# A change to a kernel

A Trainium2 kernel in raw Bass. Each change is traced through the code before it is run; then its result is given, and at the end why.

## The inputs

The reference program's inputs, by name, type and shape:

~~~text
x: float32 [12500, 16]
src: int32 [400000]
dst: int32 [400000]
edge_type_8: int32 [400000]
L0_gnn_edge_emb: float32 [8, 256]
L0_gnn_w_ih: float32 [48, 16]
L0_gnn_w_hh: float32 [48, 16]
L0_gnn_b_ih: float32 [48]
L0_gnn_b_hh: float32 [48]
L1_gnn_W1: float32 [64, 32]
L1_gnn_b1: float32 [64]
L1_gnn_W2: float32 [16, 64]
L1_gnn_b2: float32 [16]
~~~

## The kernel

This version passes the check below. Parts that the changes do not touch are left out, as marked.

~~~python
import concourse.bass as bass
from concourse import mybir
from contextlib import ExitStack
f32 = mybir.dt.float32
bf16 = mybir.dt.bfloat16
i32 = mybir.dt.int32
ALU = mybir.AluOpType
ACT = mybir.ActivationFunctionType
AX = mybir.AxisListType
P = 128
N = 12500
E = 400000
D = 16
TYPES = 8
HID = 64
TILES = 25
GROUPS = E // (P * TILES)
CH = 4
CHUNKS = -(-TILES // CH)
LO = 128
HI = -(-N // LO)
NP = 125
NJ = N // NP
TRASH = LO * HI
ROWS = TRASH + P
REPL = 5
ZC = NJ * (D + 1)
WIN = 128
HALVES = ((0, 3 * CH), (3 * CH, TILES))
LISTS = 128
EPL = E // LISTS
SLOTS = TILES * P
QUADS = 4
KT = LISTS // QUADS
ITERS = TILES * QUADS
CAP = 64
BUCKETS = HI
SENT = 255
FAR = 30000.0
def merge_exchange(n):
# ... lines 41 to 43 left out
    while p > 0:
        q, r, d = 1 << (t - 1), 0, p
        while True:
            steps.append((d, [i for i in range(n - d) if i & p == r]))
            if q == p:
# ... lines 49 to 68 left out
def view(t, pattern, *more):
    a, st, c, n = pattern
    return bass.AP(tensor=t[:, :].tensor, offset=a, ap=[[t.shape[1], P], [st, c], [1, n]] + [list(m) for m in more])
def edge_network(nc, x, src, dst, etype, edge_emb, w_ih, w_hh, b_ih, b_hh, W1, b1, W2, b2, out):
    ctx = ExitStack()
    def sb(name, shape, dt):
        return ctx.enter_context(nc.sbuf_tensor(name, shape, dt))
    def sem(name):
        return ctx.enter_context(nc.semaphore(name))
    acc_a = [nc.dram_tensor(f"acc_a{r}", [ROWS, D], f32).ap() for r in range(REPL)]
    acc_b = [nc.dram_tensor(f"acc_b{r}", [ROWS, D], f32).ap() for r in range(REPL)]
    win_a = nc.dram_tensor("win_a", [N, D + 1], f32).ap()
    win_e = nc.dram_tensor("win_e", [N, D], f32).ap()
    win_o = nc.dram_tensor("win_o", [N, D], f32).ap()
    src_d = nc.dram_tensor("src_d", [TRASH, D], f32).ap()
    zd = nc.dram_tensor("zd", [LISTS * SLOTS, 3 * D], bf16).ap()
    sd = nc.dram_tensor("sd", [LISTS * SLOTS], f32).ap()
    deg_d = nc.dram_tensor("deg_d", [TRASH], f32).ap()
    table = nc.dram_tensor("table", [N, 2 * D], f32).ap()
    ytab = nc.dram_tensor("ytab", [N * TYPES, D], f32).ap()
    with ctx:
        banks = [ctx.enter_context(nc.psum_tensor(f"bank{i}", [P, 512], f32)) for i in range(8)]
# ... lines 91 to 100 left out
        spread2I = sb("spread2I", [1, 1], i32)
        M1 = sb("M1", [2 * D, P], f32)
        M1r = sb("M1r", [P, P], f32)
        b1c = sb("b1c", [P, 1], f32)
        b2c = sb("b2c", [P, 1], f32)
        W2bd = sb("W2bd", [P, 2 * D], f32)
        W2p = sb("W2p", [P, QUADS, P], f32)
        b2r = sb("b2r", [P, 2 * D], f32)
        deg = sb("deg", [P, HI], f32)
        dis = sb("dis", [NP, NJ], f32)
        x1 = sb("x1", [NP, NJ * D], f32)
        sortK = sb("sortK", [P, SLOTS], f32)
        cnt = sb("cnt", [P, BUCKETS], f32)
        thr = sb("thr", [P, BUCKETS], f32)
        boff = sb("boff", [P, BUCKETS], f32)
        runF = sb("runF", [P, BUCKETS + 1], f32)
        runD = sb("runD", [P, BUCKETS], f32)
        runI = sb("runI", [P, BUCKETS + 2], i32)
        slot0 = sb("slot0", [P, 1], f32)
        baseC = sb("baseC", [P, 1], f32)
# ... lines 121 to 124 left out
        with ExitStack() as ph:
            def sbW(name, shape, dt):
                return ph.enter_context(nc.sbuf_tensor(name, shape, dt))
            with nc.sbuf_tensor("B_keyI", [P, SLOTS], i32) as wkeyI:
                pass
            wW = sbW("B_W", [P, 2, KT, P], bf16)
            with nc.sbuf_tensor("B_xwin", [P, LISTS, 2 * D], f32) as wxwin, nc.sbuf_tensor("B_xres", [P, KT, 2 * D], f32) as wxres:
                pass
            wOH = sbW("B_OH", [P, 2, CAP // 2, P], bf16)
            wZr = sbW("B_Zr", [P, 2, CAP, 3 * D], bf16)
            wsrcL = sbW("B_srcL", [P, ITERS + 2, KT], i32)
            wrelL = sbW("B_relL", [P, ITERS + 1, KT], bf16)
            wrelc = sbW("B_relc", [P, 2, KT], f32)
            wXPD = sbW("B_XPD", [P, LISTS, 3, 2 * D], bf16)
            wWinB = sbW("B_WinB", [P, LISTS, D], f32)
            wixg = sbW("B_ixg", [P, 2, KT], i32)
            wGB = sbW("B_GB", [P, 2, KT, 2 * D], f32)
            wXX = sbW("B_XX", [P, KT, 2, D], f32)
            wXTw = sbW("B_XTw", [P, 2, KT, 2, D], f32)
            wxxT = sbW("B_xxT", [P, 2, 512], f32)
            wHs = sbW("B_H", [P, 2, 512], f32)
            wVs = sbW("B_V", [P, 2, 512], f32)
            wWT = sbW("B_WT", [P, KT, P], bf16)
            wPR = sbW("B_PR", [P, 2, KT, 2, D], f32)
            wdot = sbW("B_dot", [P, 2, KT, 2], f32)
            wdot2 = sbW("B_dot2", [P, KT, 2], f32)
            wco = sbW("B_co", [P, KT, 2], f32)
            wXU = sbW("B_XU", [P, KT, 2, D], f32)
            wzz = sbW("B_zz", [P, 2, KT, D], f32)
            wres = sbW("B_res", [P, 2, KT, D], f32)
            wZp = sbW("B_Zp", [P, 2, 2, KT, 3, D], bf16)
            wSR = sbW("B_SR", [P, 2, CAP], f32)
            wrelS = sbW("B_relS", [P, 2, CAP], f32)
            wixr = sbW("B_ixr", [P, 2], i32)
            wSRC = sbW("B_SRC", [P, BUCKETS, D], f32)
        sel_i = sb("sel_i", [4 * TILES, 1], i32)
        sel = sb("sel", [4 * TILES, 2, TILES, P], bf16)
        baseB = sb("baseB", [P, GROUPS + 1], f32)
        baseI = sb("baseI", [1, GROUPS + 2], i32)
        srcI = sb("srcI", [P, GROUPS + 2, TILES], i32)
        dstI = sb("dstI", [P, GROUPS + 2, TILES], i32)
# ... lines 166 to 174 left out
        ACCS = 16 * (2 * REPL + 4)
# ... lines 176 to 178 left out
        def hold(eng, semaphore, value):
            eng.wait_ge(semaphore, value)
            eng.sem_inc(gate, 1)
        s_red, s_tp, s_col, s_row = (sem("s_" + k) for k in ("red", "tp", "col", "row"))
        zeros = ctx.enter_context(nc.sbuf_tensor("zeros", [P, ZC], f32))
        with nc.sbuf_tensor("ends", [P, 2, GROUPS], f32) as ends, nc.sbuf_tensor("end_col", [GROUPS, 4], f32) as end_col, \
                nc.sbuf_tensor("diag", [GROUPS, 2, GROUPS], f32) as diag, nc.sbuf_tensor("onesF", [GROUPS, P], f32) as onesF, \
                nc.sbuf_tensor("pick", [4 * TILES, 2, 2, TILES], f32) as pick, nc.sbuf_tensor("pick_i", [4 * TILES, TILES], i32) as pick_i, \
                nc.sbuf_tensor("row", [4 * TILES, 1], f32) as row, nc.Block() as block:
# ... lines 188 to 203 left out
            def _(act):
                n = 0
                act.wait_ge(s_wzero, 1)
                with nc.allow_non_contiguous_dma(reason="small transposed weights"):
                    for d, s in (
# ... lines 209 to 218 left out
                        (M1[D:2 * D, HID:P], W1[:, 0:D].rearrange("k c -> c k")),
                        (b1c[0:HID, :], b1.rearrange("(k o) -> k o", o=1)),
                        (b1c[HID:P, :], b1.rearrange("(k o) -> k o", o=1)),
                        (W2bd[0:HID, 0:D], W2.rearrange("d k -> k d")),
# ... lines 223 to 231 left out
            def _(pool):
                nc.gpsimd.iota(iota_i[:, :], pattern=[[1, P]], base=0, channel_multiplier=0)
                nc.gpsimd.iota(lane_i[:, :], pattern=[[1, 1]], base=0, channel_multiplier=1)
                nc.gpsimd.iota(sel_i[:, :], pattern=[[1, 1]], base=0, channel_multiplier=1)
                nc.gpsimd.iota(pick_i[:, :], pattern=[[1, TILES]], base=0, channel_multiplier=0)
                nc.gpsimd.memset(srcI[:, GROUPS:GROUPS + 2, :], 0)
                nc.gpsimd.memset(baseI[:, :], 0)
                nc.gpsimd.memset(dstI[:, GROUPS:GROUPS + 2, :], 0).then_inc(s_iota, 1)
            @block.tensor
            def _(pe):
                pe.wait_ge(s_red, 1)
                nc.tensor.transpose(banks[0][0:GROUPS, 0:P], ends[:, 0, :], identF[:, :])
                nc.tensor.transpose(banks[0][0:GROUPS, P:2 * P], ends[:, 1, :], identF[:, :]).then_inc(s_tp, 1)
                pe.wait_ge(s_col, 1)
                nc.tensor.matmul(banks[1][:, 0:GROUPS], onesF[:, :], diag[:, 0, :], start=True, stop=True)
                nc.tensor.matmul(banks[1][:, P:P + GROUPS], onesF[:, :], diag[:, 1, :], start=True, stop=True).then_inc(s_row, 1)
            @block.vector
            def _(dve):
                nc.vector.memset(wg[:, :], 0.0)
                nc.vector.memset(W2bd[:, :], 0.0).then_inc(s_wzero, 1)
                nc.vector.memset(zeros[:, :], 0.0).then_inc(s_zero, 1)
                nc.vector.memset(deg[:, :], 0.0)
# ... lines 254 to 303 left out
        def chunk(c):
            return CH * c, min(CH * c + CH, TILES)
        def split3(dve, parts, z, r):
            nc.vector.tensor_copy(parts(0), z)
            dve.drain()
            nc.vector.tensor_tensor(r, z, parts(0), ALU.subtract)
            dve.drain()
            nc.vector.tensor_copy(parts(1), r)
            dve.drain()
            nc.vector.tensor_tensor(r, r, parts(1), ALU.subtract)
            dve.drain()
            return nc.vector.tensor_copy(parts(2), r)
# ... lines 316 to 333 left out
        def flag(eng):
            return eng.value_load(spreadI[0:1, 0:1], min_val=0, max_val=1)
        def flag2(eng):
            return eng.value_load(spread2I[0:1, 0:1], min_val=0, max_val=1)
        def group(t, g):
            return t[:, bass.ds(g, 1), :].rearrange("p o j -> p (o j)")
        def prime(pool, accs, scat):
            for r in range(REPL):
                pool.dma_start(accs[r][TRASH:ROWS, :], zeros[:, 0:D]).then_inc(scat[r], 16)
        with ExitStack() as ph:
            def sbA(name, shape, dt):
                return ph.enter_context(nc.sbuf_tensor(name, shape, dt))
            with ExitStack() as pg:
                def sbG(name, shape, dt):
                    return pg.enter_context(nc.sbuf_tensor(name, shape, dt))
                ixs = sbG("A_ixs", [P, TILES], i32)
                ixd = sbG("A_ixd", [P, TILES], i32)
                GA = sbG("A_GA", [P, TILES, D], f32)
                XW = sbG("A_XW", [P, TILES, D], f32)
                xT = sbG("A_xT", [D, 2, 512], f32)
                HLi = sbG("A_HLi", [P, 4, TILES], i32)
                HL = sbG("A_HL", [P, 4, TILES], bf16)
                HLT = sbG("A_HLT", [4 * TILES, P], bf16)
# ... lines 357 to 360 left out
                LOH = sbG("A_LOH", [P, 2, TILES, LO], bf16)
                HIH = sbG("A_HIH", [P, 2, TILES, HI], bf16)
                Dm = sbG("A_Dm", [P, TILES, P], bf16)
                DR = sbG("A_DR", [P, TILES, P], bf16)
                fm = sbG("A_fm", [P, TILES], f32)
                t1 = sbG("A_t1", [P, TILES], f32)
                MK = sbG("A_MK", [P, TILES, TYPES], f32)
                YM = sbG("A_YM", [P, 2, CH, TYPES, D], f32)
                msg = sbG("A_msg", [P, TILES, D], f32)
                res = sbG("A_res", [P, TILES, D], f32)
                MP = sbG("A_MP", [P, 3, TILES, D], bf16)
                MZ = sbG("A_MZ", [P, TILES, D], f32)
            ixw = sbA("A_ixw", [P, TILES], i32)
            GW = sbA("A_GW", [P, TILES, D], f32)
# ... lines 375 to 378 left out
            LOW = sbA("A_LOW", [P, TILES, LO], bf16)
            HIW = sbA("A_HIW", [P, TILES, HI], bf16)
            rew = sbA("A_rew", [P, TILES, D], f32)
            W = sbA("A_W", [P, TILES, WIN], bf16)
# ... lines 383 to 401 left out
            PER = TILES // REPL
# ... lines 403 to 410 left out
            with nc.Block() as block:
                def gather(pool, g):
                    hold(pool, s["ixs"], g + 1)
                    hold(pool, s["xw"], g + 1)
                    for j in range(TILES):
                        nc.gpsimd.indirect_dma_start(out=GA[:, j, :], out_offset=None, in_=x, in_offset=bass.IndirectOffsetOnAxis(ap=ixs[:, j:j + 1], axis=0)).then_inc(s["gath"], 16)
                def scatter(pool, g):
                    hold(pool, s["mz"], g + 2)
                    hold(pool, s["ixd"], g + 1)
                    for j in range(TILES):
                        hold(pool, sc[j % REPL], 16 * (1 + PER * g + j // REPL))
                        nc.gpsimd.indirect_dma_start(out=acc_a[j % REPL], out_offset=bass.IndirectOffsetOnAxis(ap=ixd[:, j:j + 1], axis=0), in_=MZ[:, j, :], in_offset=None, compute_op=ALU.add).then_inc(sc[j % REPL], 16)
                def general_pool(pool):
                    pool.wait_ge(s_acc, ACCS)
                    prime(pool, acc_a, sc)
                    gather(pool, 0)
                    gather(pool, 1)
                    with pool.Fori(0, GROUPS - 2) as g:
                        scatter(pool, g)
                        gather(pool, g + 2)
                    scatter(pool, GROUPS - 2)
                    scatter(pool, GROUPS - 1)
                    for r in range(REPL):
                        pool.wait_ge(sc[r], 16 * (1 + PER * GROUPS))
# ... lines 435 to 553 left out
                NB = NJ // CH
                iotaP = banks[0][:, 0:P]
                def window_pool(pool):
                    hold(pool, f["ytab0"], 16 * ((NB + 1) // 2))
                    hold(pool, f["ytab1"], 16 * (NB // 2))
                    with pool.Fori(0, GROUPS) as g:
                        for h, (a, b) in enumerate(HALVES):
                            hold(pool, f[f"ixs{h}"], g + 1)
                            hold(pool, f[f"free{h}"], g + 1)
                            for j in range(a, b):
                                nc.gpsimd.indirect_dma_start(out=GW[:, j, :], out_offset=None, in_=ytab, in_offset=bass.IndirectOffsetOnAxis(ap=ixw[:, j:j + 1], axis=0)).then_inc(f[f"gath{h}"], 16)
# ... lines 565 to 581 left out
                    def next_rows(g):
                        for h, (a, b) in enumerate(HALVES):
                            act.wait_ge(f[f"gath{h}"], 16 * (b - a) * (g + 1))
                            nc.scalar.copy(ixw[:, a:b], keys[:, bass.ds(g + 1, 1), a:b].rearrange("p o j -> p (o j)")).then_inc(f[f"ixs{h}"], 1)
# ... lines 586 to 631 left out
                SORT = merge_exchange(EPL)
                def window_dve(dve):
                    def counts(g):
                        nc.vector.tensor_scalar(loI[:, :], group(srcI, g), LO - 1, None, ALU.bitwise_and)
                        nc.vector.tensor_copy(idw[:, :], group(srcI, g))
                        dve.drain()
                        nc.vector.tensor_copy(low[:, :], loI[:, :])
                        nc.vector.tensor_tensor(hiw[:, :], idw[:, :], loI[:, :], ALU.subtract)
                        dve.drain()
                        nc.vector.tensor_scalar(hiw[:, :], hiw[:, :], 1.0 / LO, None, ALU.mult)
                        dve.drain()
                        nc.vector.tensor_tensor(LOW[:, :, :], iotaP.unsqueeze(1).to_broadcast([P, TILES, LO]), low[:, :].unsqueeze(2).to_broadcast([P, TILES, LO]), ALU.is_equal)
                        nc.vector.tensor_tensor(HIW[:, :, :], iotaP[:, 0:HI].unsqueeze(1).to_broadcast([P, TILES, HI]), hiw[:, :].unsqueeze(2).to_broadcast([P, TILES, HI]), ALU.is_equal)
                        dve.drain().then_inc(s["onehot"], 1)
                    def places(g):
                        nc.vector.tensor_scalar(rel[:, :], group(dstI, g), baseB[:, bass.ds(g, 1)], None, ALU.subtract)
                        dve.drain()
                        nc.vector.tensor_tensor(W[:, :, :], iotaP.unsqueeze(1).to_broadcast([P, TILES, WIN]), rel[:, :].unsqueeze(2).to_broadcast([P, TILES, WIN]), ALU.is_equal).then_inc(f["w"], 1)
                    def messages(g, h):
                        a, b = HALVES[h]
                        hold(dve, f[f"gath{h}"], 16 * (b - a) * (g + 1))
                        nc.vector.tensor_copy(MPw[:, a:b, 0, 0:D], GW[:, a:b, :])
                        dve.drain()
                        nc.vector.tensor_tensor(rew[:, a:b, :], GW[:, a:b, :], MPw[:, a:b, 0, 0:D], ALU.subtract).then_inc(f[f"free{h}"], 1)
                        dve.drain()
                        nc.vector.tensor_copy(MPw[:, a:b, 1, 0:D], rew[:, a:b, :])
                        dve.drain()
                        nc.vector.tensor_tensor(rew[:, a:b, :], rew[:, a:b, :], MPw[:, a:b, 1, 0:D], ALU.subtract)
                        dve.drain()
                        nc.vector.tensor_copy(MPw[:, a:b, 2, 0:D], rew[:, a:b, :]).then_inc(f[f"parts{h}"], 1)
                    def degrees(g):
                        hold(dve, s["hist"], g + 1)
                        nc.vector.tensor_tensor(deg[:, :], deg[:, :], Hp[:, 0:HI], ALU.add).then_inc(s["deg"], 1)
                    def sums(g):
                        hold(dve, f["zw"], g + 1)
                        nc.vector.tensor_reduce(Rp[:, :], Zp[:, 0:3 * (D + 1)].rearrange("p (i m) -> p m i", i=3), AX.X, ALU.add).then_inc(f["wread"], 1)
                        dve.drain()
                        hold(dve, f["wload"], 16 * (g + 1))
                        nc.vector.tensor_tensor(Rw[:, :], Rp[:, :], win[:, :], ALU.add).then_inc(f["wnew"], 1)
                    def sort_step(k):
                        a, b = (sortK, sort2) if k % 2 == 0 else (sort2, sortK)
                        d, first = SORT[k]
                        for pat in patterns(first):
                            up = (pat[0] + d,) + pat[1:]
                            nc.vector.tensor_reduce(view(b, pat), view(a, pat, (d, 2)), AX.X, ALU.min)
                            nc.vector.tensor_reduce(view(b, up), view(a, pat, (d, 2)), AX.X, ALU.max)
                        pairs = set(first) | {i + d for i in first}
                        for pat in patterns([i for i in range(EPL) if i not in pairs]):
                            nc.vector.tensor_copy(view(b, pat), view(a, pat))
                        dve.drain()
# ... lines 682 to 739 left out
                def _(pool):
                    spread = flag(pool)
                    with pool.If(spread < 1):
                        window_pool(pool)
                    with pool.Else():
                        general_pool(pool)
                @block.vector
                def _(dve):
                    spread = flag(dve)
                    with dve.If(spread < 1):
                        window_dve(dve)
                    with dve.Else():
                        general_dve(dve)
                @block.scalar
                def _(act):
                    spread = flag(act)
                    with act.If(spread < 1):
                        window_act(act)
                    with act.Else():
                        general_act(act)
                @block.tensor
                def _(pe):
                    spread = flag(pe)
                    with pe.If(spread < 1):
                        window_pe(pe)
                    with pe.Else():
                        general_pe(pe)
                @block.sync
                def _(sp):
                    spread = flag(sp)
                    with sp.If(spread < 1):
                        window_sync(sp)
                    with sp.Else():
                        sp.wait_ge(s_acc, ACCS)
        with ExitStack() as ph:
            def sbN(name, shape, dt):
                return ph.enter_context(nc.sbuf_tensor(name, shape, dt))
            NB = 4
            STEPS = 5
            TURNS = NJ // (NB * STEPS)
# ... lines 780 to 798 left out
            with nc.Block() as block:
                @block.sync
                def _(sp):
# ... lines 802 to 814 left out
                    for c in range(QUADS):
                        sp.dma_start(M1r[2 * D * c:2 * D * (c + 1), :], M1[:, :]).then_inc(n_rep, 16)
                    sp.wait_ge(n_rep, 16 * QUADS)
                    sp.wait_ge(n_tab, 1)
# ... lines 819 to 821 left out
                def _(pool):
                    prime(pool, acc_b, scB)
# ... lines 824 to 845 left out
                def _(pe):
# ... lines 847 to 852 left out
                    with pe.Fori(0, TURNS) as b:
                        hold(pe, n_stage, b + 1)
                        for k in range(STEPS + 1):
# ... lines 856 to 860 left out
                            if k > 0:
                                hold(pe, n_ts, 1 + STEPS * b + k)
                                hold(pe, n_gs, 1 + STEPS * b + max(k - 2, 0))
                                for i in range(NB):
                                    last = nc.tensor.matmul(banks[2 + (k - 1) % 2][0:NP, 64 * i:64 * (i + 1)], mxT[:, (k - 1) % 2, NP * i:NP * (i + 1)], wg[:, :], start=True, stop=True)
                                last.then_inc(n_gp, 1)
                @block.vector
                def _(dve):
# ... lines 869 to 872 left out
                    with dve.If(spread < 1):
                        nc.vector.tensor_copy(mx[:, :, 0:D], wa[:, :, 0:D])
                        nc.vector.tensor_scalar(runF[:, 0:BUCKETS], cnt[:, :], -0.5, EPL / 2, ALU.mult, ALU.add)
                        nc.vector.memset(runF[:, BUCKETS:BUCKETS + 1], float(EPL))
                        dve.drain()
                        nc.vector.tensor_tensor(runD[:, :], runF[:, 1:BUCKETS + 1], runF[:, 0:BUCKETS], ALU.subtract)
                        nc.vector.memset(runI[:, BUCKETS:BUCKETS + 2], 0)
                        nc.vector.tensor_scalar(runI[:, 0:BUCKETS], runF[:, 0:BUCKETS], slot0[:, 0:1], None, ALU.add)
                        dve.drain()
                        nc.vector.tensor_reduce(bad[:, 1:2], runD[:, :], AX.X, ALU.max)
                        dve.drain()
                        nc.vector.tensor_scalar(bad[:, 1:2], bad[:, 1:2], CAP + 0.5, None, ALU.is_ge)
                        dve.drain()
                        nc.vector.tensor_tensor(bad[:, 1:2], bad[:, 0:1], bad[:, 1:2], ALU.add)
                    with dve.Else():
                        nc.vector.memset(bad[:, 1:2], 1.0)
                        dve.wait_ge(n_acc, 16 * REPL)
                        for r in range(1, REPL):
                            nc.vector.tensor_tensor(ms[0][:, :], ms[0][:, :], ms[r][:, :], ALU.add)
                            dve.drain()
                        nc.vector.tensor_tensor(mx[:, :, 0:D], v3(ms[0]), wa[:, :, 0:D], ALU.add)
                    nc.vector.tensor_copy(mx[:, :, D:2 * D], v3(xn))
                    nc.vector.memset(W2p[:, :, :], 0.0)
                    dve.drain().then_inc(n_mx, 1)
                    dve.sem_inc(n_bad, 1)
                    for c in range(QUADS):
                        nc.vector.tensor_copy(W2p[:, c, 2 * D * c:2 * D * (c + 1)], W2bd[:, :])
                    dve.wait_ge(n_badp, 1)
                    nc.vector.tensor_reduce(bad[0:1, 0:1], banks[5][0:1, 0:P], AX.X, ALU.max)
                    nc.vector.tensor_copy(baseR[:, :], banks[5][0:1, P:2 * P])
                    nc.vector.tensor_copy(baseL[:, :], banks[5][0:1, P:2 * P])
                    dve.drain()
                    nc.vector.tensor_tensor(baseD[:, 0:LISTS - 2], baseR[:, 2:LISTS], baseR[:, 0:LISTS - 2], ALU.subtract)
# ... lines 906 to 941 left out
        with ExitStack() as ph:
            def sbB(name, shape, dt):
                return ph.enter_context(nc.sbuf_tensor(name, shape, dt))
            with ExitStack() as pg:
                def sbG(name, shape, dt):
                    return pg.enter_context(nc.sbuf_tensor(name, shape, dt))
                ixg = sbG("BG_ixg", [P, 2, TILES], i32)
                ixz = sbG("BG_ixz", [P, 2, TILES], i32)
                GB = sbG("BG_GB", [P, 2, TILES, 2 * D], f32)
                XX = sbG("BG_XX", [P, TILES, 2, D], f32)
                XT = sbG("BG_XT", [P, 2, TILES, D], f32)
# ... lines 953 to 955 left out
                HL = sbG("BG_HL", [P, 4, TILES], bf16)
                HLT = sbG("BG_HLT", [4 * TILES, P], bf16)
# ... lines 958 to 960 left out
                DR = sbG("BG_DR", [P, TILES, P], bf16)
                fm = sbG("BG_fm", [P, 2, TILES], f32)
                t1 = sbG("BG_t1", [P, 2, TILES], f32)
                AB = sbG("BG_AB", [P, TILES, 2, D], f32)
                PR = sbG("BG_PR", [P, 7, TILES, D], f32)
# ... lines 966 to 971 left out
                ZB = sbG("BG_ZB", [P, 2, TILES, D], f32)
# ... lines 973 to 975 left out
            PER = 2 * TILES // REPL
# ... lines 977 to 986 left out
            VSPLIT = 16
            bank_z = [banks[4], banks[5]]
            with nc.Block() as block:
                def gather(pool, g):
                    hold(pool, s["ixg"], g + 1)
                    hold(pool, s["cp"], g + 1)
                    for k in range(2):
                        for j in range(TILES):
                            nc.gpsimd.indirect_dma_start(out=GB[:, k, j, :], out_offset=None, in_=table, in_offset=bass.IndirectOffsetOnAxis(ap=ixg[:, k, j:j + 1], axis=0)).then_inc(s[f"gath{k}"], 16)
                def scatter(pool, g):
                    hold(pool, s["zb"], g + 2)
                    hold(pool, s["ixz"], g + 1)
                    for q in range(2 * TILES):
                        k, j, r = q // TILES, q % TILES, q % REPL
                        hold(pool, scB[r], 16 * (1 + PER * g + q // REPL))
                        nc.gpsimd.indirect_dma_start(out=acc_b[r], out_offset=bass.IndirectOffsetOnAxis(ap=ixz[:, k, j:j + 1], axis=0), in_=ZB[:, k, j, :], in_offset=None, compute_op=ALU.add).then_inc(scB[r], 16)
                def general_pool(pool):
                    gather(pool, 0)
                    gather(pool, 1)
                    with pool.Fori(0, GROUPS - 2) as g:
                        scatter(pool, g)
                        gather(pool, g + 2)
                    scatter(pool, GROUPS - 2)
                    scatter(pool, GROUPS - 1)
                    for r in range(REPL):
                        pool.wait_ge(scB[r], 16 * (1 + PER * GROUPS))
                def diffuse(dve, xs, xd):
                    A, B = AB[:, :, 0, :], AB[:, :, 1, :]
# ... lines 1015 to 1092 left out
                def general_act(act):
                    act.sem_inc(s["t_sb"], 2)
                    act.sem_inc(s["h_sb"], 2)
                    act.sem_inc(s["cp"], 1)
                    act.sem_inc(s["zb"], 1)
                    with act.Fori(0, GROUPS) as g:
# ... lines 1099 to 1107 left out
                        for c in range(CHUNKS + 1):
                            if c < CHUNKS:
                                a, b = chunk(c)
                                hold(act, s["h_ps"], CHUNKS * g + c + 1)
                                hold(act, s["t_ps"], CHUNKS * g + c + 1)
                                nc.scalar.copy(xxT[:, c % 2, 0:P * (b - a)], Tp[c % 2][0:2 * D, 0:P * (b - a)]).then_inc(s["t_sb"], 1)
                            if c > 0:
                                a, b = chunk(c - 1)
                                hold(act, s["h_ps"], 2 + CHUNKS * g + c)
                                hold(act, s["hfree"], CHUNKS * g + c)
                                nc.scalar.activation(Hs[:, (c - 1) % 2, 0:P * (b - a)], Hp[(c - 1) % 2][:, 0:P * (b - a)], ACT.Relu, bias=b1c[:, :]).then_inc(s["h_sb"], 1)
                        for r in range(REPL):
                            hold(act, scB[r], 16 * (1 + PER * g))
# ... lines 1121 to 1124 left out
                def general_pe(pe):
                    pe.sem_inc(s["h_ps"], 2)
                    pe.sem_inc(s["hfree"], 2)
                    pe.sem_inc(s["z_ps"], 1)
                    with pe.Fori(0, GROUPS) as g:
# ... lines 1130 to 1132 left out
                        def numbers(k):
                            for c in range(CHUNKS):
                                a, b = chunk(c)
                                hold(pe, s["d_sb"], CHUNKS * (2 * g + k) + c + 1)
                                for j in range(a, b):
                                    last = nc.tensor.matmul(Bp[:, P * (j - a):P * (j - a + 1)], sel[:, k, j, :], HLT[:, :], start=True, stop=True)
                                last.then_inc(s["b_ps"], 1)
                        numbers(0)
# ... lines 1141 to 1143 left out
                        for c in range(CHUNKS + 2):
                            if c < CHUNKS:
                                a, b = chunk(c)
                                hold(pe, s["t_sb"], CHUNKS * g + c + 1)
                                for j in range(a, b):
                                    last = nc.tensor.transpose(Tp[c % 2][0:2 * D, P * (j - a):P * (j - a + 1)], XX[:, j, :, :].rearrange("p k m -> p (k m)"), identF[:, :])
                                last.then_inc(s["t_ps"], 1)
                            if 0 < c <= CHUNKS:
                                a, b = chunk(c - 1)
                                hold(pe, s["t_sb"], 2 + CHUNKS * g + c)
                                hold(pe, s["h_sb"], CHUNKS * g + c)
                                nc.tensor.matmul(Hp[(c - 1) % 2][:, 0:P * (b - a)], M1[:, :], xxT[:, (c - 1) % 2, 0:P * (b - a)], start=True, stop=True).then_inc(s["h_ps"], 1)
                            if c > 1:
                                a, b = chunk(c - 2)
                                hold(pe, s["h_sb"], 2 + CHUNKS * g + c - 1)
                                for j in range(a, b):
                                    v, o = (Vp[0], j) if j < VSPLIT else (Vp[1], j - VSPLIT)
                                    last = nc.tensor.matmul(v[:, 2 * D * o:2 * D * (o + 1)], Hs[:, c % 2, P * (j - a):P * (j - a + 1)], W2bd[:, :], start=True, stop=True)
                                last.then_inc(s["hfree"], 1)
                        pe.drain().then_inc(s["v_ps"], 1)
                        hold(pe, s["v_use"], g + 1)
# ... lines 1165 to 1167 left out
                                for i in range(3):
                                    last = nc.tensor.matmul(bank_z[k][:, D * j:D * (j + 1)], Dm[:, k, j, :], ZPt[:, i, k, j, :], start=(i == 0), stop=(i == 2))
                        last.then_inc(s["z_ps"], 1)
                WTR = 8
                HALF = KT // 2
                STACK = QUADS * 2 * D
                SUMS_AT = 5
                zrows = zd.rearrange("(q k t e) w -> t q e k w", q=QUADS, k=KT, e=P)
                def window_pool(pool):
                    with pool.Fori(0, TILES) as t:
                        for q in range(QUADS):
                            it = QUADS * t + q
                            hold(pool, f["ixg"], it + 1)
                            hold(pool, f["cp"], it + 1)
                            for k in range(KT):
                                nc.gpsimd.indirect_dma_start(out=wGB[:, q % 2, k, :], out_offset=None, in_=table, in_offset=bass.IndirectOffsetOnAxis(ap=wixg[:, q % 2, k:k + 1], axis=0)).then_inc(f[f"gath{q % 2}"], 16)
                    hold(pool, f["sd"], 16)
                    for y in range(2):
                        hold(pool, f[f"zst{y}"], 16 * (ITERS // 2 + 1))
                    with pool.Fori(0, BUCKETS // 2) as i:
                        for u in range(2):
                            b = 2 * i + u
                            hold(pool, f["ixr"], b + 1)
                            hold(pool, f["s_ps"], b + 1)
                            nc.gpsimd.indirect_dma_start(out=wSR[:, u, :], out_offset=None, in_=sd.rearrange("(n o) -> n o", o=1), in_offset=bass.IndirectOffsetOnAxis(ap=wixr[:, u:u + 1], axis=0)).then_inc(f[f"run{u}"], 16)
                            nc.gpsimd.indirect_dma_start(out=wZr[:, u, :, :].rearrange("p j w -> p (j w)"), out_offset=None, in_=zd, in_offset=bass.IndirectOffsetOnAxis(ap=wixr[:, u:u + 1], axis=0)).then_inc(f[f"run{u}"], 16)
                def window_sync(sp):
                    for p in range(LISTS):
                        base = sp.value_load(baseL[0:1, p:p + 1], min_val=0, max_val=N - WIN)
                        sp.dma_start(wxwin[:, p, :], table[bass.ds(base, WIN), :]).then_inc(f["xload"], 16)
                    sp.wait_ge(f["sd_sb"], 1)
                    sp.dma_start(sd.rearrange("(p i) -> p i", p=LISTS), sortK[:, :]).then_inc(f["sd"], 16)
                    with sp.Fori(0, TILES) as t:
                        for q in range(QUADS):
# ... lines 1202 to 1209 left out
                    sp.wait_ge(f["src"], 1)
                    sp.dma_start(src_d.rearrange("(b l) w -> l b w", l=LO), wSRC[:, :, :]).then_inc(f["srcst"], 16)
                    sp.wait_ge(f["wst"], 16 * LISTS)
                    sp.wait_ge(f["srcst"], 16)
                def window_act(act):
                    def step(it, t, q):
# ... lines 1216 to 1228 left out
                        nc.scalar.copy(wXTw[:, y, :, 0, :], wGB[:, y, :, D:2 * D])
                        nc.scalar.copy(wixg[:, y, :], wsrcL[:, bass.ds(it + 2, 1), :].rearrange("p o k -> p (o k)")).then_inc(f["ixg"], 1)
                        act.drain().then_inc(f["cp"], 1)
                        for h in range(2):
                            act.wait_ge(f["t_ps"], 2 * it + h + 1)
                            nc.scalar.copy(wxxT[:, h, :], banks[h][:, :]).then_inc(f["t_sb"], 1)
                        def vectors(h):
                            act.wait_ge(f["hfree"], 2 + 2 * QUADS * it + QUADS * (h + 1))
                            nc.scalar.activation(wVs[:, h, :], banks[4][:, :], ACT.Identity, bias=b2c[:, :]).then_inc(f["v_sb"], 1)
                        for r in range(2 * QUADS):
                            hold(act, f["hfree"], 1 + 2 * QUADS * it + r)
                            act.wait_ge(f["h_ps"], 2 * QUADS * it + r + 1)
                            nc.scalar.activation(wHs[:, r % 2, :], banks[2 + r % 2][:, :], ACT.Relu, bias=b1c[:, :]).then_inc(f["h_sb"], 1)
                            if r == QUADS:
                                vectors(0)
                        vectors(1)
                        for h in range(2):
                            act.wait_ge(f["v_ps"], 2 * it + h + 1)
                            nc.scalar.activation(wPR[:, 0, HALF * h:HALF * (h + 1), :, :].rearrange("p j k m -> p (j k m)"), banks[5 + h][:, :], ACT.Square).then_inc(f["sq"], 1)
                    act.sem_inc(f["hfree"], 2)
                    act.sem_inc(f["cp"], 2)
                    act.sem_inc(f["work"], 2)
                    act.sem_inc(f["s_ps"], 2)
                    act.sem_inc(f["s_sb"], 2)
                    hold(act, f["keyf"], 1)
                    for y in range(2):
                        nc.scalar.copy(wixg[:, y, :], wsrcL[:, y, :]).then_inc(f["ixg"], 1)
# ... lines 1256 to 1258 left out
                    for u in range(2):
                        nc.scalar.copy(wixr[:, u:u + 1], runI[:, u:u + 1]).then_inc(f["ixr"], 1)
                    with act.Fori(0, BUCKETS // 2) as i:
                        for u in range(2):
                            b = 2 * i + u
                            act.wait_ge(f[f"run{u}"], 32 * (i + 1))
                            nc.scalar.copy(wixr[:, u:u + 1], runI[:, bass.ds(b + 2, 1)]).then_inc(f["ixr"], 1)
                            act.wait_ge(f["s_ps"], b + 3)
                            nc.scalar.copy(wSRC[:, bass.ds(b, 1), :].rearrange("p o m -> p (o m)"), banks[u][:, 0:D]).then_inc(f["s_sb"], 1)
                    act.drain().then_inc(f["src"], 1)
                def window_pe(pe):
                    def sums(it, y):
                        hold(pe, f["parts"], it + 2)
                        hold(pe, f["added"], it + 2)
                        for k in range(KT):
                            for i in range(3):
                                last = nc.tensor.matmul(banks[7][:, D * k:D * (k + 1)], wW[:, y, k, :], wZp[:, y, 1, k, i, :], start=(i == 0), stop=(i == 2))
                        last.then_inc(f["zw"], 1)
                    def step(it, q):
# ... lines 1278 to 1293 left out
                        hold(pe, f["cp"], it + 3)
                        for h in range(2):
                            for c in range(QUADS):
                                g = QUADS * h + c
                                last = nc.tensor.transpose(banks[h][:, P * c:P * (c + 1)], wXX[:, QUADS * g:QUADS * (g + 1), :, :].rearrange("p j k m -> p (j k m)"), identF[:, :])
                            last.then_inc(f["t_ps"], 1)
                        def layer2(r):
                            h, c = r // QUADS, r % QUADS
                            hold(pe, f["h_sb"], 2 * QUADS * it + r + 1)
                            if c == 0:
                                hold(pe, f["v_sb"], 2 * it + h)
                            nc.tensor.matmul(banks[4][:, :], W2p[:, c, :], wHs[:, r % 2, :], start=(c == 0), stop=(c == QUADS - 1)).then_inc(f["hfree"], 1)
                        for r in range(2 * QUADS):
                            h, c = r // QUADS, r % QUADS
                            if c == 0:
                                hold(pe, f["t_sb"], 2 * it + h + 1)
                            if r >= 2:
                                hold(pe, f["h_sb"], 2 * QUADS * it + r - 1)
                            nc.tensor.matmul(banks[2 + r % 2][:, :], M1r[2 * D * c:2 * D * (c + 1), :], wxxT[2 * D * c:2 * D * (c + 1), h, :], start=True, stop=True).then_inc(f["h_ps"], 1)
                            if r >= 1:
                                layer2(r - 1)
                            if r == SUMS_AT:
                                sums(it - 1, 1 - y)
                        layer2(2 * QUADS - 1)
                        hold(pe, f["work"], it + 2)
                        for h in range(2):
                            hold(pe, f["v_sb"], 2 * it + h + 1)
                            for c in range(QUADS):
                                last = nc.tensor.transpose(banks[5 + h][:, P * c:P * (c + 1)], wVs[:, h, P * c:P * (c + 1)], identF[:, :])
                            last.then_inc(f["v_ps"], 1)
                    pe.sem_inc(f["added"], 1)
                    for r in range(7):
                        a, b = QUADS * r, min(QUADS * (r + 1), TILES)
                        for t in range(a, b):
                            last = nc.tensor.transpose(banks[r][:, P * (t - a):P * (t - a + 1)], sortK[:, P * t:P * (t + 1)], identF[:, :])
                        last.then_inc(f["keyt"], 1)
                    with pe.Fori(0, TILES) as t:
                        for q in range(QUADS):
                            step(QUADS * t + q, q)
                    sums(ITERS - 1, 1)
                    with pe.Fori(0, BUCKETS // 2) as i:
                        for u in range(2):
                            b = 2 * i + u
                            hold(pe, f["s_sb"], b + 1)
                            for v in range(2):
                                hold(pe, f["oh"], 2 * b + v + 1)
                                for j in range(CAP // 2):
                                    for k in range(3):
                                        last = nc.tensor.matmul(banks[u][:, 0:D], wOH[:, v, j, :], wZr[:, u, CAP // 2 * v + j, D * k:D * (k + 1)], start=(v == 0 and j == 0 and k == 0), stop=(v == 1 and j == CAP // 2 - 1 and k == 2))
                                last.then_inc(f["ohfree"], 1)
                            pe.drain().then_inc(f["s_ps"], 1)
                def window_dve(dve):
                    def places(it, y):
                        nc.vector.tensor_copy(wrelc[:, y, :], wrelL[:, bass.ds(it, 1), :].rearrange("p o k -> p (o k)"))
                        dve.drain()
                        for k in range(KT):
                            nc.vector.tensor_scalar(wW[:, y, k, :], iotaB[:, :], wrelc[:, y, k:k + 1], None, ALU.is_equal)
                        dve.drain().then_inc(f["w"], 1)
                    def add_sums(it, q):
                        nc.vector.tensor_tensor(wWinB[:, KT * q:KT * (q + 1), :].rearrange("p k m -> p (k m)"), banks[7][:, :], wWinB[:, KT * q:KT * (q + 1), :].rearrange("p k m -> p (k m)"), ALU.add).then_inc(f["added"], 1)
                    AB = [banks[5 + h][:, :].rearrange("p (j k m) -> p j k m", k=2, m=D) for h in range(2)]
                    part = [slice(HALF * h, HALF * (h + 1)) for h in range(2)]
                    def over(v, h):
                        return v[:, part[h], :].unsqueeze(3).to_broadcast([P, HALF, 2, D])
                    def diffuse(it, t, q):
                        y = q % 2
                        XT = wXTw[:, y, :, :, :]
# ... lines 1361 to 1450 left out
                def _(pool):
                    spread = flag2(pool)
                    with pool.If(spread < 1):
                        window_pool(pool)
                    with pool.Else():
                        general_pool(pool)
                @block.vector
                def _(dve):
                    spread = flag2(dve)
                    with dve.If(spread < 1):
                        window_dve(dve)
                    with dve.Else():
                        general_dve(dve)
                @block.scalar
                def _(act):
                    spread = flag2(act)
                    with act.If(spread < 1):
                        window_act(act)
                    with act.Else():
                        general_act(act)
                @block.tensor
                def _(pe):
                    spread = flag2(pe)
                    with pe.If(spread < 1):
                        window_pe(pe)
                    with pe.Else():
                        general_pe(pe)
                @block.sync
                def _(sp):
                    spread = flag2(sp)
                    with sp.If(spread < 1):
                        window_sync(sp)
                    with sp.Else():
                        sp.sem_inc(gate, 1)
        with ExitStack() as ph:
            def sbF(name, shape, dt):
                return ph.enter_context(nc.sbuf_tensor(name, shape, dt))
# ... lines 1488 to 1497 left out
                def _(sp):
                    for r in range(REPL):
                        sp.dma_start(ms[r][:, :], acc_b[r][0:N, :].rearrange("(p j) w -> p (j w)", p=NP)).then_inc(f_acc[r - 1] if r else f_load, 16)
                    for r, t in enumerate((win_e, win_o, src_d[0:N, :])):
                        sp.dma_start(wb[r][:, :], t.rearrange("(p j) w -> p (j w)", p=NP)).then_inc(f_acc[REPL - 1 + r], 16)
                    sp.wait_ge(f_y, 1)
                    sp.dma_start(out.rearrange("(p j) w -> p (j w)", p=NP), x1[:, :]).then_inc(f_out, 16)
                    sp.wait_ge(f_out, 16)
                @block.scalar
                def _(act):
                    act.wait_ge(f_var, 1)
                    nc.scalar.activation(var[:, :], var[:, :], ACT.Sqrt).then_inc(f_sd, 1)
# ... lines 1510 to 1525 left out
_INS = ["x", "src", "dst", "edge_type_8", "L0_gnn_edge_emb", "L0_gnn_w_ih", "L0_gnn_w_hh", "L0_gnn_b_ih", "L0_gnn_b_hh",
        "L1_gnn_W1", "L1_gnn_b1", "L1_gnn_W2", "L1_gnn_b2"]
def kernel(**inputs):
# ... lines 1529 to 1534 left out
    for name in _INS:
        a = _np.ascontiguousarray(inputs[name])
        arrays[f"in_{name}_dram"] = a
        args.append(nc.dram_tensor(f"in_{name}_dram", a.shape, _mybir.dt.from_np(a.dtype), kind="ExternalInput").ap())
    args.append(nc.dram_tensor("out_0_dram", (N, D), f32, kind="ExternalOutput").ap())
# ... lines 1540 to 1543 left out
~~~

## The check

Each version is built for the chip and then run in the instruction-level simulator with its race detector on. The run must end, and the outputs must be finite and agree with the reference within bounds. A version can fail by a data race, a semaphore race, a deadlock, NaN or inf, wrong values, a read of memory that it has not written, or a refusal by the build. The simulator fills memory that was never written with NaN and refuses most reads of bytes that still belong to an earlier tile.

## Change 1, to the kernel above

~~~diff
--- before.py
+++ after.py
@@ -104,7 +104,6 @@
         b1c = sb("b1c", [P, 1], f32)
         b2c = sb("b2c", [P, 1], f32)
         W2bd = sb("W2bd", [P, 2 * D], f32)
-        W2p = sb("W2p", [P, QUADS, P], f32)
         b2r = sb("b2r", [P, 2 * D], f32)
         deg = sb("deg", [P, HI], f32)
         dis = sb("dis", [NP, NJ], f32)
@@ -131,7 +130,8 @@
             with nc.sbuf_tensor("B_xwin", [P, LISTS, 2 * D], f32) as wxwin, nc.sbuf_tensor("B_xres", [P, KT, 2 * D], f32) as wxres:
                 pass
             wOH = sbW("B_OH", [P, 2, CAP // 2, P], bf16)
-            wZr = sbW("B_Zr", [P, 2, CAP, 3 * D], bf16)
+            wSRC = sbW("B_SRC", [P, BUCKETS, D], f32)
+            wZr = sortK[:, 0:CAP * 3 * D].bitcast(bf16).rearrange("p (u j w) -> p u j w", u=2, j=CAP)
             wsrcL = sbW("B_srcL", [P, ITERS + 2, KT], i32)
             wrelL = sbW("B_relL", [P, ITERS + 1, KT], bf16)
             wrelc = sbW("B_relc", [P, 2, KT], f32)
@@ -142,7 +142,7 @@
             wXX = sbW("B_XX", [P, KT, 2, D], f32)
             wXTw = sbW("B_XTw", [P, 2, KT, 2, D], f32)
             wxxT = sbW("B_xxT", [P, 2, 512], f32)
-            wHs = sbW("B_H", [P, 2, 512], f32)
+            wHs = sbW("B_H", [P, 2, QUADS, 512], f32)
             wVs = sbW("B_V", [P, 2, 512], f32)
             wWT = sbW("B_WT", [P, KT, P], bf16)
             wPR = sbW("B_PR", [P, 2, KT, 2, D], f32)
@@ -156,7 +156,6 @@
             wSR = sbW("B_SR", [P, 2, CAP], f32)
             wrelS = sbW("B_relS", [P, 2, CAP], f32)
             wixr = sbW("B_ixr", [P, 2], i32)
-            wSRC = sbW("B_SRC", [P, BUCKETS, D], f32)
         sel_i = sb("sel_i", [4 * TILES, 1], i32)
         sel = sb("sel", [4 * TILES, 2, TILES, P], bf16)
         baseB = sb("baseB", [P, GROUPS + 1], f32)
@@ -892,11 +891,8 @@
                             dve.drain()
                         nc.vector.tensor_tensor(mx[:, :, 0:D], v3(ms[0]), wa[:, :, 0:D], ALU.add)
                     nc.vector.tensor_copy(mx[:, :, D:2 * D], v3(xn))
-                    nc.vector.memset(W2p[:, :, :], 0.0)
                     dve.drain().then_inc(n_mx, 1)
                     dve.sem_inc(n_bad, 1)
-                    for c in range(QUADS):
-                        nc.vector.tensor_copy(W2p[:, c, 2 * D * c:2 * D * (c + 1)], W2bd[:, :])
                     dve.wait_ge(n_badp, 1)
                     nc.vector.tensor_reduce(bad[0:1, 0:1], banks[5][0:1, 0:P], AX.X, ALU.max)
                     nc.vector.tensor_copy(baseR[:, :], banks[5][0:1, P:2 * P])
@@ -1171,7 +1167,6 @@
                 WTR = 8
                 HALF = KT // 2
                 STACK = QUADS * 2 * D
-                SUMS_AT = 5
                 zrows = zd.rearrange("(q k t e) w -> t q e k w", q=QUADS, k=KT, e=P)
                 def window_pool(pool):
                     with pool.Fori(0, TILES) as t:
@@ -1232,20 +1227,21 @@
                         for h in range(2):
                             act.wait_ge(f["t_ps"], 2 * it + h + 1)
                             nc.scalar.copy(wxxT[:, h, :], banks[h][:, :]).then_inc(f["t_sb"], 1)
-                        def vectors(h):
-                            act.wait_ge(f["hfree"], 2 + 2 * QUADS * it + QUADS * (h + 1))
+                        for h in range(2):
+                            act.wait_ge(f["h_ps"], 2 * it + h + 1)
+                            hold(act, f["hfree"], 2 * it + h + 1)
+                            for c in range(QUADS):
+                                last = nc.scalar.activation(wHs[:, h, c, :], banks[c][:, :], ACT.Relu, bias=b1c[:, :])
+                            last.then_inc(f["h_sb"], 1)
+                        for h in range(2):
+                            act.wait_ge(f["hfree"], 2 + 2 * it + h + 1)
                             nc.scalar.activation(wVs[:, h, :], banks[4][:, :], ACT.Identity, bias=b2c[:, :]).then_inc(f["v_sb"], 1)
-                        for r in range(2 * QUADS):
-                            hold(act, f["hfree"], 1 + 2 * QUADS * it + r)
-                            act.wait_ge(f["h_ps"], 2 * QUADS * it + r + 1)
-                            nc.scalar.activation(wHs[:, r % 2, :], banks[2 + r % 2][:, :], ACT.Relu, bias=b1c[:, :]).then_inc(f["h_sb"], 1)
-                            if r == QUADS:
-                                vectors(0)
-                        vectors(1)
                         for h in range(2):
                             act.wait_ge(f["v_ps"], 2 * it + h + 1)
                             nc.scalar.activation(wPR[:, 0, HALF * h:HALF * (h + 1), :, :].rearrange("p j k m -> p (j k m)"), banks[5 + h][:, :], ACT.Square).then_inc(f["sq"], 1)
                     act.sem_inc(f["hfree"], 2)
+                    act.sem_inc(f["h_sb"], 1)
+                    act.sem_inc(f["v_sb"], 1)
                     act.sem_inc(f["cp"], 2)
                     act.sem_inc(f["work"], 2)
                     act.sem_inc(f["s_ps"], 2)
@@ -1297,27 +1293,26 @@
                                 g = QUADS * h + c
                                 last = nc.tensor.transpose(banks[h][:, P * c:P * (c + 1)], wXX[:, QUADS * g:QUADS * (g + 1), :, :].rearrange("p j k m -> p (j k m)"), identF[:, :])
                             last.then_inc(f["t_ps"], 1)
-                        def layer2(r):
-                            h, c = r // QUADS, r % QUADS
-                            hold(pe, f["h_sb"], 2 * QUADS * it + r + 1)
-                            if c == 0:
-                                hold(pe, f["v_sb"], 2 * it + h)
-                            nc.tensor.matmul(banks[4][:, :], W2p[:, c, :], wHs[:, r % 2, :], start=(c == 0), stop=(c == QUADS - 1)).then_inc(f["hfree"], 1)
-                        for r in range(2 * QUADS):
-                            h, c = r // QUADS, r % QUADS
-                            if c == 0:
-                                hold(pe, f["t_sb"], 2 * it + h + 1)
-                            if r >= 2:
-                                hold(pe, f["h_sb"], 2 * QUADS * it + r - 1)
-                            nc.tensor.matmul(banks[2 + r % 2][:, :], M1r[2 * D * c:2 * D * (c + 1), :], wxxT[2 * D * c:2 * D * (c + 1), h, :], start=True, stop=True).then_inc(f["h_ps"], 1)
-                            if r >= 1:
-                                layer2(r - 1)
-                            if r == SUMS_AT:
-                                sums(it - 1, 1 - y)
-                        layer2(2 * QUADS - 1)
+                        def layer1(h):
+                            hold(pe, f["h_sb"], 2 * it + h + 1)
+                            for c in range(QUADS):
+                                last = nc.tensor.matmul(banks[c][:, :], M1r[2 * D * c:2 * D * (c + 1), :], wxxT[2 * D * c:2 * D * (c + 1), h, :], start=True, stop=True)
+                            last.then_inc(f["h_ps"], 1)
+                        def layer2(h):
+                            hold(pe, f["h_sb"], 2 * it + h + 2)
+                            hold(pe, f["v_sb"], 2 * it + h + 1)
+                            for c in range(QUADS):
+                                last = nc.tensor.matmul(banks[4][2 * D * c:2 * D * (c + 1), :], W2bd[:, :], wHs[:, h, c, :], start=True, stop=True)
+                            last.then_inc(f["hfree"], 1)
+                        hold(pe, f["t_sb"], 2 * it + 2)
+                        layer1(0)
+                        sums(it - 1, 1 - y)
+                        layer1(1)
+                        layer2(0)
+                        layer2(1)
                         hold(pe, f["work"], it + 2)
                         for h in range(2):
-                            hold(pe, f["v_sb"], 2 * it + h + 1)
+                            hold(pe, f["v_sb"], 2 * it + h + 2)
                             for c in range(QUADS):
                                 last = nc.tensor.transpose(banks[5 + h][:, P * c:P * (c + 1)], wVs[:, h, P * c:P * (c + 1)], identF[:, :])
                             last.then_inc(f["v_ps"], 1)
~~~

### Trace

**Step 1. The hunks in order.**
- `W2p` (4*128*4 = 2048 bytes per partition) is removed.
- `wZr` becomes a bf16 view of `sortK`. `wSRC` moves up to follow `wOH`.
- `wHs` grows from `[P, 2, 512]` to `[P, 2, QUADS, 512]`.
- The old `wSRC` line goes.
- In the N phase the `W2p` memset and the four `W2bd` copies go.
- `SUMS_AT` goes.
- `window_act` runs four Relu per half from banks 0..3 with one `h_sb`, then both vector activations. `h_sb` and `v_sb` each get an initial 1.
- `window_pe` gets `layer1(h)` into banks 0..3 and `layer2(h)` into 32-partition strips of bank 4. `sums` sits between `layer1(0)` and `layer1(1)`. The later `v_sb` wait grows by one.

**Step 2. Space.** `wZr` held 2*64*48*2 = 12288 bytes and is gone. `wHs` goes from 4096 to 2*4*512*4 = 16384, which is +12288. `wSRC` only moves. The window region keeps its total size, and the 2048 bytes of `W2p` are freed. Nothing grows.

**Step 3. Does the view fit `sortK`?** `sortK[:, 0:CAP * 3 * D]` is 3072 fp32 columns of 3200. As bf16 that is 6144 elements, and 2*64*48 = 6144. For `u=1` the run starts at element 3072 and ends at 6143. The flattened destination `[P, 3072]` is contiguous, and its partition step is still one `sortK` row. The view fits.

**Step 4. Is `sortK` dead when the gathers land?** Its readers in this phase's printed code are the PE transposes at the start of `window_pe` and `sp.dma_start(sd..., sortK[:, :]).then_inc(f["sd"], 16)`. The pool runs `hold(pool, f["sd"], 16)` before its bucket loop, so the store has completed. It also holds `zst0` and `zst1` at 16*51 = 816, which come from rows made by the iterations, long after the key transposes that open the PE stream. The DVE edits of `sortK` precede `sd_sb`, which gates the store. Some of `window_dve` is left out, so a later DVE read cannot be excluded by sight; the printed bucket data comes through `wSR`. For reuse within the loop, the pool holds `s_ps` at `b + 1`, with 2 preset, so slot `u` is rewritten only after bucket `b-2` was drained on PE. The printed lines close the overlay.

**Step 5. What do the moved tensors now overlay?** `wxwin` is 128*32*4 = 16384 bytes and `wxres` is 32*32*4 = 4096, so they end 20480 past `wW`. `wOH` is 16384 and `wSRC` is 98*16*4 = 6272, 22656 together. `wsrcL` therefore begins past the staging pair, with 2176 bytes to spare. Of the window tensors, `wxres` overlaps `wSRC` only, and ACT writes `wSRC` in the bucket loop, after `run{u}` and `s_ps`, when the staging is long consumed. `wkeyI` is 12800 bytes and lies inside the 16384 of `wW`. Other names above shift, but they overlay tensors that this branch likely does not use, as they did before.

**Step 6. `W2p` removed: who supplies the weights?** `W2bd` is zeroed in the first block and filled by the ACT weight loads, and `general_pe` reads it in this same phase. No wait left with the removed lines: `dve.drain().then_inc(n_mx, 1)` still covers the `mx` copy. The printed lines hold no other reader of `W2p`.

**Step 7. Is the new `layer2` legal and equal?** `lhsT = W2bd[:, :]` is 128 by 32 and `wHs[:, h, c, :]` is 128 by 512, so the output is 32 by 512 fp32, one bank. Output partitions start at 0, 32, 64 and 96; the Trainium skill's TensorE page allows exactly these as column tiles. Does the repeated `start=True` hurt a sibling? On the PSUM page the clear covers the bank times the written quadrants, so each strip clears only its own. They are column tiles of one row span, not different row tiles. The old form padded each weight block with zeros and summed, so row 32c+m held the same product. The values match.

**Step 8. `h_sb` and `h_ps`, preset 1 and 0.** For `it=0`, `layer1(0)` waits `h_sb` 1, met by the preset, and gives `h_ps` 1. Relu(0) waits 1 and gives `h_sb` 2. `layer1(1)` waits 2, so banks 0..3 have been read, and gives `h_ps` 2. Relu(1) gives 3. `layer2(0)` waits 2 and `layer2(1)` waits 3. For `it=50`, `layer1(0)` waits 101 = 1 + 100, so all earlier Relus are done. For `it=99` the waits are 199, 200, 200 and 201; the total is 1 + 200 = 201. Exact.

**Step 9. `hfree`, preset 2.** Relu(h) writes `wHs[:, h]`, last read by `layer2(h)` of `it-1`, whose count is 2 + 2(it-1) + h + 1 = 2it + h + 1. That is the held value. The vector activation waits 2 + 2it + h + 1: 3 and 4 at `it=0`, and 201 and 202 at `it=99`, against a total of 202. It cannot read bank 4 early.

**Step 10. `v_sb`, preset 1.** `layer2(0)` at `it=0` waits 1; `layer2(1)` waits 2, after the first vector activation read bank 4. The transposes wait 2 and 3, one for each `wVs` half. At `it=99` they are 199, 200 and then 200, 201. When ACT rewrites `wVs` in the next iteration, it has already passed both `v_ps` waits.

**Step 11. Banks 0 and 1 are shared with the input transposes.** Can `layer1(0)` overwrite transposes that ACT still copies? `hold(pe, f["t_sb"], 2 * it + 2)` requires both copies. Can the next iteration's transposes meet a Relu read? PE has passed the `h_sb` wait 2it+3 in `layer2(1)`, so Relu(1) is done. Part of PE `step` is left out; its accesses to any of banks 0..3 at the top of the next trip follow the same wait. In the same trip the hold on `cp` at `it+3` precedes everything here.

**Step 12. One increment for a group.** Four Relus carry a single `h_sb` on the last. ScalarE is a strict FIFO, and the increment belongs to the last instruction; the code likewise lets `s_wzero` on a second memset cover the memset of `wg`. For the PE groups, the TensorE page has matmuls finishing in program order, so `h_ps` and `hfree` cover all four. Each group's accesses are covered.

**Step 13. Can the moved `sums` block?** `sums(it - 1, 1 - y)` holds `parts` and `added` at `it + 1`. These come from DVE work on the previous iteration, whose `v_ps` PE has already issued. ACT needs only `layer1(0)` to make Relu(0), which is issued before. For `it=0` it holds 1 on each, as before; the printed preset is `added`, and that of `parts` is unseen but unchanged. Bank 7 is disjoint from the banks ACT reads. No cycle appears: `layer1`, Relu, `layer1`, Relu, `layer2`, vector, `layer2`, vector.

**Step 14. Weighing.** No fault was found. The riskiest new access is the gather into `wZr` over `sortK`, closed by `hold(pool, f["sd"], 16)`; next is `layer1(0)` over banks 0 and 1, closed by the `t_sb` hold at `2 * it + 2`. What remains is the unseen DVE and `step` lines. The forecast is that the version passes.

Verdict before the run: it passes the check (chance of passing: 83 in 100).

### Result

The version passed the check. It also gave the right result on a Trainium2 chip.

## Why change 1 passed

A near version failed with a data race:

~~~text
RaceCondition: Single-core race (core 0)
WRITE(B_xres) without proper synchronization with prior op READ(B_srcL) which is Activation instruction #436, but this WRITE is only synchronized with Activation instructions through #435.
Prior Instruction I-9643 : ACT TensorCopy out=[dt.int32@B_ixg_set:[[64, 128], [1, 32]]] in=[dt.int32@B_srcL_set:[[3264, 128], [1, 32]]]  update:S[B_ixg]++1
Current Instruction I-8799 : DVE TensorTensor out=[dt.float32@B_xres_set:[[1024, 128], [1, 1024]]] in=[dt.float32@B_xwin_set:[[4096, 128], [1, 1024]], dt.bfloat16@B_XPD_set:[[12288, 128], [96, 32], [1, 32]]] op=AluOpType.subtract 
~~~

From that version to this one:

~~~diff
--- before.py
+++ after.py
@@ -131,4 +131,5 @@
                 pass
             wOH = sbW("B_OH", [P, 2, CAP // 2, P], bf16)
+            wSRC = sbW("B_SRC", [P, BUCKETS, D], f32)
             wZr = sortK[:, 0:CAP * 3 * D].bitcast(bf16).rearrange("p (u j w) -> p u j w", u=2, j=CAP)
             wsrcL = sbW("B_srcL", [P, ITERS + 2, KT], i32)
@@ -156,5 +157,4 @@
             wrelS = sbW("B_relS", [P, 2, CAP], f32)
             wixr = sbW("B_ixr", [P, 2], i32)
-            wSRC = sbW("B_SRC", [P, BUCKETS, D], f32)
         sel_i = sb("sel_i", [4 * TILES, 1], i32)
         sel = sb("sel", [4 * TILES, 2, TILES, P], bf16)
~~~

The easiest place to break was the byte position of `wsrcL`. `wxwin` (16384 bytes per partition) and `wxres` (4096) are allocated and released just after `wW`, so later tensors reuse those 20480 bytes.

With `wZr` turned into a view of `sortK`, something else must cover them. `wOH` takes 16384, and `wSRC = sbW("B_SRC", [P, BUCKETS, D], f32)`, moved up, takes 6272. `wsrcL` then starts at 22656, past the staging by 2176 bytes. Of the window tensors, `wxres` now shares bytes only with `wSRC`, which ACT writes in the bucket loop.

In the near version `wSRC` stood last, so `wsrcL` (13056 bytes) started at 16384 and covered all of `wxres`. The message names that pair: ACT instruction I-9643 reads `B_srcL` into `B_ixg`, DVE instruction I-8799 writes `B_xres`, and DVE is synchronised with ACT only through #435, while the read is #436.

In the kernel before the change, `wOH` plus `wZr` (28672) kept the two apart.

The deciding rule comes from the code's allocation order and the message: tensors on reused bytes need an ordering between their accesses. The pass and the correct chip result agree.

The trace in hindsight. Step 5 decided it: `wsrcL` "begins past the staging pair, with 2176 bytes to spare", and 22656 - 20480 = 2176. That is the margin the near version lacked. Step 14 ranked the gather over `sortK` and the reuse of banks 0 and 1 above it, though no run shown failed there.

The counts in steps 8 to 10 recompute: `h_sb` ends at 201, `hfree` at 202, `v_sb` at 201.

Step 5's remark on the other shifted names rested on left-out uses, as did step 4 on later DVE reads of `sortK`, step 11 on the top of `step`, and step 13 on the preset of `parts`. The pass settles these for the path the test took; the other branch is not shown to have run.

To carry over. When a tensor in a hand-laid region is removed or turned into a view, add up in bytes where each later tensor now starts against any staging tensors released at the same base, and find the ordering for each new overlap.
